# A change to a kernel

A Trainium2 kernel in Tile. Each change is traced through the code before it is run; then its result is given, and at the end why.

## The inputs

From the reference program:

~~~python
kernel_name = 'mk_seq_postln_d4_jaxref_r4_6b13e6'
~~~

The reference program's inputs, by name, type and shape:

~~~text
L0_attn_x: float32 [2, 1024, 1024]
L0_attn_Wqk_w: float32 [256, 1024]
L0_attn_Wqk_b: float32 [256]
L0_attn_Wv_w: float32 [128, 1024]
L0_attn_Wv_b: float32 [128]
L0_attn_Wo_w: float32 [1024, 128]
L0_attn_Wo_b: float32 [1024]
L0_ffn_up: float32 [16, 64, 256]
L0_ffn_down: float32 [16, 256, 64]
L0_ffn_perm: int32 [1024]
L1_attn_conv_w: float32 [3, 1024, 768]
L1_attn_conv_b: float32 [768]
L1_attn_wq: float32 [256, 16, 64]
L1_attn_bq: float32 [16, 64]
L1_attn_wk: float32 [256, 16, 64]
L1_attn_bk: float32 [16, 64]
L1_attn_wv: float32 [256, 16, 64]
L1_attn_bv: float32 [16, 64]
L1_attn_wo: float32 [16, 64, 256]
L1_attn_bo: float32 [256]
L1_attn_proj_w: float32 [256, 1024]
L1_attn_proj_b: float32 [1024]
L1_ffn_weight: float32 [1024, 1024]
L1_ffn_bias: float32 [1024]
L1_ffn_gate_w: float32 [8, 1024]
L1_ffn_in_channel_scale: float32 [8, 1024]
L1_ffn_out_channel_scale: float32 [8, 1024]
L2_attn_in_proj_w: float32 [1024, 4096]
L2_attn_conv_w: float32 [2048, 4]
L2_attn_conv_b: float32 [2048]
L2_attn_x_proj_w: float32 [96, 2048]
L2_attn_dt_proj_w: float32 [2048, 64]
L2_attn_dt_bias: float32 [2048]
L2_attn_A_log: float32 [2048, 16]
L2_attn_D_param: float32 [2048]
L2_attn_out_proj_w: float32 [1024, 2048]
L2_attn_dt_ln_w: float32 [64]
L2_attn_B_ln_w: float32 [16]
L2_attn_C_ln_w: float32 [16]
L2_ffn_w_packed: int32 [1024, 512]
L2_ffn_w_scales: float32 [1024, 8]
L2_ffn_perm: int32 [1024]
L2_ffn_bias: float32 [1024]
L3_attn_Wqkv: float32 [1024, 768]
L3_attn_bqkv: float32 [768]
L3_attn_Wo: float32 [256, 1024]
L3_attn_bo: float32 [1024]
L3_ffn_base_W: float32 [1024, 1024]
L3_ffn_base_b: float32 [1024]
L3_ffn_router_W: float32 [15, 1024]
L3_ffn_router_b: float32 [15]
L3_ffn_A: float32 [8, 16, 1024]
L3_ffn_B: float32 [8, 1024, 16]
L3_ffn_expert_map: int32 [15]
~~~

## The kernel

This version passes the check below. Parts that the changes do not touch are left out, as marked.

~~~python
import math
from contextlib import ExitStack
import concourse.bass as bass
import concourse.tile as tile
from concourse import mybir
from concourse.masks import make_identity
F = mybir.dt.float32
I = mybir.dt.int32
R = mybir.dt.float32r
AF = mybir.ActivationFunctionType
ALU = mybir.AluOpType
AX = mybir.AxisListType
PSUM = bass.MemoryType.PSUM
DRAM = bass.MemoryType.DRAM
P = 128
B = 2
S = 1024
D = 1024
NT = S // P
KD = D // P
HALF = 512
class Net:
    def __init__(self, ctx, tc, ins, out):
        self.tc, self.nc, self.i, self.out = tc, tc.nc, ins, out
        nc = self.nc
        self.const = ctx.enter_context(tc.tile_pool(name="const", bufs=1))
        self.wp = ctx.enter_context(tc.tile_pool(name="wp", bufs=10))
        self.bp = ctx.enter_context(tc.tile_pool(name="bp", bufs=2))
        self.sp = ctx.enter_context(tc.tile_pool(name="sp", bufs=3))
        self.pp = ctx.enter_context(tc.tile_pool(name="pp", bufs=8, space=PSUM))
        self.dp = ctx.enter_context(tc.tile_pool(name="dp", bufs=1, space=DRAM))
        self.count = 0
        self.evacs = 0
        c = self.const
        self.x = c.tile([P, NT, D], F, name="x")
        self.xT = c.tile([P, KD, S + 2], F, name="xT")
        nc.gpsimd.memset(self.xT[:, :, 0:1], 0.0)
        nc.gpsimd.memset(self.xT[:, :, S + 1 : S + 2], 0.0)
        self.ident = c.tile([P, P], F, name="ident")
        make_identity(nc, self.ident)
        self.eps5 = c.tile([P, 1], F, name="eps5")
        nc.gpsimd.memset(self.eps5, 1e-5)
        self.eps6 = c.tile([P, 1], F, name="eps6")
        nc.gpsimd.memset(self.eps6, 1e-6)
    def nm(self, s):
        self.count += 1
        return f"{s}_{self.count}"
    def ps(self):
        return self.pp.tile([P, HALF], F, tag="ps", name=self.nm("ps"))
    def small(self, shape, tag, dtype=F):
        return self.sp.tile(shape, dtype, tag=tag, name=self.nm(tag))
    def w(self, src=None, rows=P):
        t = self.wp.tile([P, 1024], F, tag="w", name=self.nm("w"))
        if src is not None:
            n = src.shape[-1]
            self.nc.sync.dma_start(t[:rows, :n], src)
        return t
    def param(self, pool, name, shape, dtype=F):
        t = pool.tile(shape, dtype, name=self.nm(name))
        self.nc.sync.dma_start(t, self.i[name])
        return t
    def row(self, name):
        t = self.bp.tile([P, D], F, tag="row", name=self.nm("row"))
        self.nc.sync.dma_start(t, self.i[name].partition_broadcast(P))
        return t
    def evac(self, out, in_):
        self.evacs += 1
        if self.evacs % 2:
            self.nc.vector.tensor_copy(out, in_)
        else:
            self.nc.scalar.copy(out, in_)
    def mm(self, out, pairs):
        n = len(pairs)
        for j, (lhsT, rhs) in enumerate(pairs):
            self.nc.tensor.matmul(out, lhsT, rhs, start=j == 0, stop=j == n - 1)
    def xcols(self, k, t0, n):
        return self.xT[:, k, 1 + t0 : 1 + t0 + n]
    def load_x(self, b):
        for tt in range(NT):
            self.nc.sync.dma_start(self.x[:, tt, :], self.i["x"][b, tt * P : (tt + 1) * P, :])
            self.to_xT(tt)
    def to_xT(self, tt):
        nc = self.nc
        for g in range(2):
            p = self.ps()
            for j in range(4):
                k = 4 * g + j
                nc.tensor.transpose(p[:, j * P : (j + 1) * P], self.x[:, tt, k * P : (k + 1) * P], self.ident)
            self.evac(
                self.xT[:, 4 * g : 4 * g + 4, 1 + tt * P : 1 + (tt + 1) * P],
                p.rearrange("p (k t) -> p k t", k=4),
            )
    def add_row(self, row):
        for tt in range(NT):
            self.nc.gpsimd.tensor_tensor(self.x[:, tt, :], self.x[:, tt, :], row, ALU.add)
    def add_x(self, tt, half, p):
        xs = self.x[:, tt, half * HALF : (half + 1) * HALF]
        self.nc.vector.tensor_tensor(xs, xs, p, ALU.add)
    def ln(self, tt):
        nc = self.nc
        st = self.small([P, 2, 6], "st")
        for h in range(2):
            nc.vector.bn_stats(st[:, h, :], self.x[:, tt, h * HALF : (h + 1) * HALF])
        mv = self.small([P, 2], "mv")
        nc.vector.bn_aggr(mv, st.rearrange("p a b -> p (a b)"))
        sd = self.small([P, 1], "sd")
        nc.scalar.activation(sd, mv[:, 1:2], AF.Sqrt, bias=self.eps5)
        rs = self.small([P, 1], "rs")
        nc.vector.reciprocal(rs, sd)
        nc.vector.tensor_scalar(self.x[:, tt, :], self.x[:, tt, :], mv[:, 0:1], rs, ALU.subtract, ALU.mult)
    def softmax_rows(self, t, shape, tag):
        nc = self.nc
        p, a, n = shape
        m = self.small([p, a], tag + "m")
        nc.vector.tensor_reduce(m, t, AX.X, ALU.max)
        nc.vector.tensor_tensor(t, t, m.unsqueeze(2).to_broadcast(shape), ALU.subtract)
        nc.scalar.activation(t, t, AF.Exp)
        s = self.small([p, a], tag + "s")
        nc.vector.tensor_reduce(s, t, AX.X, ALU.add)
        r = self.small([p, a], tag + "r")
        nc.vector.reciprocal(r, s)
        nc.vector.tensor_tensor(t, t, r.unsqueeze(2).to_broadcast(shape), ALU.mult)
    def l0_attn(self, b):
# ... lines 124 to 126 left out
        row = self.row("l0_bo")
        self.add_row(row)
        with self.tc.tile_pool(name=self.nm("l0a"), bufs=1) as lp, self.tc.tile_pool(name=self.nm("l0pt"), bufs=2) as ptp:
            bias = self.param(lp, "l0_bqkv", [P, 3])
            qT = lp.tile([P, 2, S], F, name=self.nm("qT"))
            kT = lp.tile([P, 2, S], F, name=self.nm("kT"))
            v = lp.tile([P, NT, 8, 32], F, name=self.nm("v"))
            ao = lp.tile([P, NT, P], F, name=self.nm("ao"))
# ... lines 135 to 138 left out
            nmax = [lp.tile([P, P], F, name=self.nm("nmax")) for _ in range(4)]
            for t in nmax:
                nc.gpsimd.memset(t, 0.0)
            for th in range(2):
                ts = slice(th * HALF, (th + 1) * HALF)
                for s, dst in ((0, qT), (1, kT), (2, v)):
# ... lines 145 to 148 left out
                    st = ptp.tile([P, HALF], F, tag="st", bufs=4, name=self.nm("st"))
# ... lines 150 to 161 left out
            for th in range(2):
# ... lines 163 to 186 left out
                for g in range(2):
                    po = self.ps()
                    for kt in range(NT):
# ... lines 190 to 199 left out
                        pt = ptp.tile([P, 4, HALF], F, tag="pt", bufs=3, name=self.nm("pt"))
# ... lines 201 to 210 left out
                    oT = ptp.tile([P, HALF], F, tag="oT", name=self.nm("oT"))
# ... lines 212 to 218 left out
                    on = ptp.tile([P, 16, 16], F, tag="on", name=self.nm("on"))
# ... lines 220 to 231 left out
                for tt in range(4 * th, 4 * th + 4):
                    p = self.ps()
                    nc.tensor.transpose(p[:, :P], ao[:, tt, :], self.ident)
                    aoT = ptp.tile([P, P], F, tag="aoT", name=self.nm("aoT"))
# ... lines 236 to 242 left out
    def l0_ffn(self, b):
# ... lines 244 to 246 left out
        xd = self.dp.tile([D, S], F, name=self.nm("xd"))
        yd = self.dp.tile([D, S], F, name=self.nm("yd"))
        with self.tc.tile_pool(name=self.nm("l0f"), bufs=1) as lp, self.tc.tile_pool(name=self.nm("l0g"), bufs=2) as gp:
# ... lines 250 to 252 left out
            for j in range(KD):
                t = lp.tile([P, S], F, tag="t", bufs=9, name=self.nm("t"))
# ... lines 255 to 257 left out
                o = gp.tile([P, S], F, tag="o", name=self.nm("o"))
                for th in range(2):
                    po = self.ps()
                    gl = gp.tile([P, 2, 2, HALF], F, tag="g", bufs=3, name=self.nm("g"))
# ... lines 262 to 292 left out
            for k in range(KD):
                t = lp.tile([P, S], F, tag="t", bufs=9, name=self.nm("t"))
# ... lines 295 to 306 left out
    def l1_attn(self, b):
        nc, i = self.nc, self.i
        row = self.row("l1_projb")
        self.add_row(row)
        with self.tc.tile_pool(name=self.nm("l1a"), bufs=1) as lp, self.tc.tile_pool(name=self.nm("l1s"), bufs=2) as spool:
# ... lines 312 to 315 left out
            mask = lp.tile([P, P], F, name=self.nm("mask"))
# ... lines 317 to 321 left out
            qkv = lp.tile([P, 6, S], F, name=self.nm("qkv"))
# ... lines 323 to 337 left out
            for th in range(2):
                ts = slice(th * HALF, (th + 1) * HALF)
                qh = lp.tile([P, 8, HALF], F, tag="qh", name=self.nm("qh"))
                kh = lp.tile([P, 8, HALF], F, tag="kh", name=self.nm("kh"))
                vh = lp.tile([P, 4, D], F, tag="vh", name=self.nm("vh"))
# ... lines 343 to 387 left out
                o2 = spool.tile([P, 2, HALF], F, tag="o2", bufs=1, name=self.nm("o2"))
# ... lines 389 to 412 left out
    def l1_softmax(self, p, mask, spool):
        nc = self.nc
        s = spool.tile([P, 4, P], F, tag="s", bufs=4, name=self.nm("s"))
# ... lines 416 to 418 left out
        nm = self.small([P, 4], "l1m")
        nc.vector.tensor_reduce(nm, s, AX.X, ALU.max, negate=True)
# ... lines 421 to 431 left out
        pt = spool.tile([P, HALF], F, tag="pt", bufs=4, name=self.nm("pt"))
        nc.vector.tensor_copy(pt, p)
        return pt
    def l1_ffn(self, b):
        nc, i = self.nc, self.i
        row = self.row("l1_fb")
        self.add_row(row)
        with self.tc.tile_pool(name=self.nm("l1f"), bufs=1) as lp, self.tc.tile_pool(name=self.nm("l1t"), bufs=2) as tp:
# ... lines 440 to 442 left out
            ws = lp.tile([P, KD, D], R, name=self.nm("ws"))
# ... lines 444 to 449 left out
            rt = lp.tile([P, NT, 8], F, name=self.nm("rt"))
            nc.vector.tensor_copy(rt, p[:, :64].rearrange("p (t e) -> p t e", e=8))
            self.softmax_rows(rt, [P, NT, 8], "l1f")
            rT = lp.tile([8, S], F, name=self.nm("rT"))
# ... lines 454 to 458 left out
            for th in range(2):
                hi = lp.tile([P, KD, HALF], R, tag="hi", name=self.nm("hi"))
                lo = lp.tile([P, KD, HALF], R, tag="lo", name=self.nm("lo"))
                for k in range(KD):
                    p = self.ps()
                    nc.tensor.matmul(
                        p, ics[:, k * P : (k + 1) * P], rT[:, th * HALF : (th + 1) * HALF], start=True, stop=True
                    )
                    xs = self.xcols(k, th * HALF, HALF)
                    nc.vector.tensor_tensor(xs, xs, p, ALU.mult)
                    nc.scalar.copy(hi[:, k, :], xs)
                    nc.vector.tensor_tensor(lo[:, k, :], xs, hi[:, k, :].bitcast(F), ALU.subtract)
                for q in range(4):
                    tt = 4 * th + q
                    for nh in range(2):
                        ns = slice(nh * HALF, (nh + 1) * HALF)
                        p = self.ps()
                        nc.tensor.matmul(p, rT[:, tt * P : (tt + 1) * P], ocs[:, ns], start=True, stop=True)
                        os = tp.tile([P, HALF], F, tag="os", name=self.nm("os"))
                        nc.scalar.copy(os, p)
                        p = self.ps()
                        self.mm(
                            p, [(t[:, k, q * P : (q + 1) * P], ws[:, k, ns]) for k in range(KD) for t in (hi, lo)]
                        )
                        nc.vector.tensor_tensor(os, os, p, ALU.mult)
                        self.add_x(tt, nh, os)
                    self.ln(tt)
                    self.to_xT(tt)
    def l2_attn(self, b):
        nc, i = self.nc, self.i
        NCH, N, R, T = 16, 16, 64, 256
        bcd = self.dp.tile([2 * N, S], F, name=self.nm("bcd"))
        with (
            self.tc.tile_pool(name=self.nm("l2a"), bufs=1) as lp,
            self.tc.tile_pool(name=self.nm("l2bc"), bufs=9) as bcp,
            self.tc.tile_pool(name=self.nm("l2t"), bufs=2) as tp,
        ):
            cw = self.param(lp, "l2_convw", [P, NCH, 4])
            cb = self.param(lp, "l2_convb", [P, NCH])
            dtb = self.param(lp, "l2_dtb", [P, NCH])
            dpar = self.param(lp, "l2_D", [P, NCH])
            A = self.param(lp, "l2_Alog", [P, NCH, N])
            nc.scalar.activation(A, A, AF.Exp)
            nc.vector.tensor_scalar(A, A, -1.0, None, ALU.mult)
            lnw = lp.tile([P, R + 2 * N], F, name=self.nm("lnw"))
            nc.sync.dma_start(lnw, i["l2_lnw"].partition_broadcast(P))
            hist = lp.tile([P, NCH, 3], F, name=self.nm("hist"))
            nc.gpsimd.memset(hist, 0.0)
            hst = lp.tile([P, NCH, N], F, name=self.nm("hst"))
            nc.gpsimd.memset(hst, 0.0)
            for u in range(2):
                u0 = u * HALF
                xc = lp.tile([P, NCH, HALF], F, tag="xc", name=self.nm("xc"))
                for c in range(NCH):
                    w = self.w(i["l2_in"][c])
                    p = self.ps()
                    self.mm(p, [(w[:, k * P : (k + 1) * P], self.xcols(k, u0, HALF)) for k in range(KD)])
                    xp = tp.tile([P, HALF + 3], F, tag="xp", name=self.nm("xp"))
                    nc.gpsimd.tensor_copy(xp[:, 0:3], hist[:, c, :])
                    nc.scalar.copy(xp[:, 3:], p)
                    nc.gpsimd.tensor_copy(hist[:, c, :], xp[:, HALF:])
                    acc = xc[:, c, :]
                    nc.vector.tensor_scalar(
                        acc, xp[:, 0:HALF], cw[:, c, 0:1], cb[:, c : c + 1], ALU.mult, ALU.add
                    )
                    for k in range(1, 4):
                        nc.vector.scalar_tensor_tensor(
                            acc, xp[:, k : k + HALF], cw[:, c, k : k + 1], acc, ALU.mult, ALU.add
                        )
                    nc.scalar.activation(acc, acc, AF.Silu)
                wx = [self.w(i["l2_xp"][j]) for j in range(2)]
                pT = self.ps()
                NF = R + 2 * N
                for tt in range(4):
                    p = self.ps()
                    self.mm(
                        p[:, :NF],
                        [
                            (xc[:, c, tt * P : (tt + 1) * P], wx[c // 8][:, (c % 8) * NF : (c % 8 + 1) * NF])
                            for c in range(NCH)
                        ],
                    )
                    pn = tp.tile([P, NF], F, tag="pn", name=self.nm("pn"))
                    nc.scalar.activation(pn, p[:, :NF], AF.Square)
                    ss = self.small([P, 3], "ss")
                    for j, (lo, n) in enumerate(((0, R), (R, N), (R + N, N))):
                        nc.vector.tensor_reduce(ss[:, j : j + 1], pn[:, lo : lo + n], AX.X, ALU.add)
                    nc.scalar.activation(ss[:, 0:1], ss[:, 0:1], AF.Sqrt, bias=self.eps6, scale=1.0 / R)
                    last = nc.scalar.activation(ss[:, 1:3], ss[:, 1:3], AF.Sqrt, bias=self.eps6, scale=1.0 / N)
                    rr = self.small([P, 3], "rr")
                    nc.vector.reciprocal(rr, ss)
                    for j, (lo, n) in enumerate(((0, R), (R, N), (R + N, N))):
                        nc.vector.scalar_tensor_tensor(
                            pn[:, lo : lo + n], p[:, lo : lo + n], rr[:, j : j + 1], lnw[:, lo : lo + n], ALU.mult, ALU.mult
                        )
                    nc.tensor.transpose(pT[:NF, tt * P : (tt + 1) * P], pn, self.ident)
                dbc = lp.tile([NF, HALF], F, tag="dbc", name=self.nm("dbc"))
                nc.vector.tensor_copy(dbc, pT[:NF, :])
                nc.gpsimd.dma_start(bcd[:, u0 : u0 + HALF], dbc[R:NF, :])
                wd = [self.w(i["l2_dtw"][j], R) for j in range(2)]
                with self.tc.issue_after(last.ins):
                    table = nc.scalar.preload_act_table_set("natural_log_exp_and_others")
                for s in range(2):
                    l0 = s * T
                    t0 = u0 + l0
                    bc = []
                    for j in range(8):
                        t = bcp.tile([P, 4, T], F, tag="bc", name=self.nm("bc"))
                        nc.gpsimd.dma_start(t, bcd[4 * j : 4 * j + 4, t0 : t0 + T].partition_broadcast(P))
                        bc.append(t)
                    for c in range(NCH):
                        self.l2_chunk(
                            c, t0, xc[:, c, l0 : l0 + T], dbc[0:R, l0 : l0 + T], wd, bc, hst, A, dtb, dpar, tp, table
                        )
                for nh in range(2):
                    acc = [self.ps() for _ in range(4)]
                    for c2 in range(NCH // 2):
                        w = self.w(i["l2_out"][nh, c2])
                        for cc in range(2):
                            c = 2 * c2 + cc
                            for tt in range(4):
                                nc.tensor.matmul(
                                    acc[tt],
                                    xc[:, c, tt * P : (tt + 1) * P],
                                    w[:, cc * HALF : (cc + 1) * HALF],
                                    start=c == 0,
                                    stop=c == NCH - 1,
                                )
                    for tt in range(4):
                        self.add_x(4 * u + tt, nh, acc[tt])
                for tt in range(4):
                    self.ln(4 * u + tt)
                    self.to_xT(4 * u + tt)
    def l2_chunk(self, c, t0, xc, dtr, wd, bc, hst, A, dtb, dpar, tp, table):
        nc, i = self.nc, self.i
        T, R = 256, 64
        def tmp(tag, bufs=1):
            return tp.tile([P, T], F, tag=tag, bufs=bufs, name=self.nm(tag))
        p = self.ps()
        nc.tensor.matmul(p[:, :T], wd[c // 8][:R, (c % 8) * P : (c % 8 + 1) * P], dtr, start=True, stop=True)
        e = tmp("e")
        with self.tc.issue_after(table.ins):
            nc.scalar.activation(e, p[:, :T], AF.Abs, bias=dtb[:, c : c + 1])
        nc.scalar.activation(e, e, AF.Exp, scale=-1.0)
        dt = tmp("dt", 2)
        nc.vector.tensor_scalar(dt, p[:, :T], dtb[:, c : c + 1], 0.0, ALU.add, ALU.max)
        one = tmp("one")
        nc.gpsimd.tensor_scalar(one, e, 1.0, None, ALU.add)
        lg = tmp("lg")
        nc.scalar.activation(lg, one, AF.Ln)
        nc.gpsimd.tensor_scalar(one, one, 1.0, None, ALU.subtract)
        nc.gpsimd.tensor_tensor(e, e, one, ALU.subtract)
        nc.gpsimd.tensor_tensor(lg, lg, e, ALU.add)
        nc.vector.tensor_tensor(dt, dt, lg, ALU.add)
        dtx = tmp("dtx", 2)
        nc.vector.tensor_tensor(dtx, dt, xc, ALU.mult)
        w = self.w(i["l2_in"][16 + c])
        pz = self.ps()
        self.mm(pz[:, :T], [(w[:, k * P : (k + 1) * P], self.xcols(k, t0, T)) for k in range(KD)])
        sz = tmp("sz")
        nc.scalar.activation(sz, pz[:, :T], AF.Exp, scale=-1.0)
        nc.vector.tensor_scalar(sz, sz, 3e38, 1.0, ALU.min, ALU.add)
        nc.vector.reciprocal(sz, sz)
        nc.vector.tensor_tensor(sz, sz, pz[:, :T], ALU.mult)
        py = self.ps()
        for j in range(4):
            dA = self.w().rearrange("p (n t) -> p n t", n=4)
            h = self.w().rearrange("p (n t) -> p n t", n=4)
            for n in range(4):
                nc.scalar.activation(dA[:, n, :], dt, AF.Exp, scale=A[:, c, 4 * j + n : 4 * j + n + 1])
            nc.vector.tensor_tensor(h, bc[j], dtx.unsqueeze(1).to_broadcast([P, 4, T]), ALU.mult)
            for n in range(4):
                nc.vector.tensor_tensor_scan(
                    h[:, n, :], dA[:, n, :], h[:, n, :], hst[:, c, 4 * j + n : 4 * j + n + 1], ALU.mult, ALU.add
                )
            nc.gpsimd.tensor_copy(hst[:, c, 4 * j : 4 * j + 4], h[:, :, T - 1])
            nc.vector.tensor_tensor(dA, h, bc[4 + j], ALU.mult)
            for n in range(4):
                nc.tensor.matmul(
                    py[:, :T], self.ident, dA[:, n, :], start=j == 0 and n == 0, stop=j == 3 and n == 3
                )
        nc.vector.scalar_tensor_tensor(xc, xc, dpar[:, c : c + 1], py[:, :T], ALU.mult, ALU.add)
        nc.vector.tensor_tensor(xc, xc, sz, ALU.mult)
    def l2_dequant(self):
        nc, i = self.nc, self.i
        self.wq = self.dp.tile([D, D], F, name="wq")
        with self.tc.tile_pool(name="deq", bufs=1) as lp:
            idx = self.param(lp, "l2_perm", [P, 4, 2], I)
            for c in range(4):
                sc = self.w()
                for g in range(2):
                    nc.sync.dma_start(
                        sc[64 * g : 64 * g + 64, :], i["l2_scales"][2 * c + g].partition_broadcast(64)
                    )
                pk = lp.tile([P, D], I, tag="pk", name=self.nm("pk"))
                nc.sync.dma_start(pk, i["l2_packed"][c * P : (c + 1) * P, :])
                for s in range(2):
                    q = lp.tile([P, D], I, tag="q", name=self.nm("q"))
                    if s == 0:
                        nc.vector.tensor_scalar(q, pk, 15, None, ALU.bitwise_and)
                    else:
                        nc.vector.tensor_scalar(q, pk, 4, 15, ALU.logical_shift_right, ALU.bitwise_and)
                    f = self.w()
                    nc.vector.scalar_tensor_tensor(f, q, 8.0, sc, ALU.subtract, ALU.mult)
                    nc.gpsimd.indirect_dma_start(
                        out=self.wq[:],
                        out_offset=bass.IndirectOffsetOnAxis(ap=idx[:, c, s : s + 1], axis=0),
                        in_=f,
                        in_offset=None,
                    )
    def l2_ffn(self, b):
        row = self.row("l2_fb")
        self.add_row(row)
        wt = [self.w(self.wq[k * P : (k + 1) * P, :]) for k in range(KD)]
        for tt in range(NT):
            for nh in range(2):
                p = self.ps()
                self.mm(p, [(self.xcols(k, tt * P, P), wt[k][:, nh * HALF : (nh + 1) * HALF]) for k in range(KD)])
                self.add_x(tt, nh, p)
            self.ln(tt)
            self.to_xT(tt)
    def l3_attn(self, b):
        nc, i = self.nc, self.i
        row = self.row("l3_bo")
        self.add_row(row)
        wt = [self.w(i["l3_wqkv"][k]) for k in range(KD)]
        with self.tc.tile_pool(name=self.nm("l3a"), bufs=1) as lp, self.tc.tile_pool(name=self.nm("l3p"), bufs=2) as tp:
            bqk = self.param(lp, "l3_bqk", [P, 4])
            bv = lp.tile([P, 256], F, name=self.nm("bv"))
            nc.sync.dma_start(bv, i["l3_bv"].partition_broadcast(P))
            qk = lp.tile([P, 4, S], F, name=self.nm("qk"))
            v = lp.tile([P, NT, 256], F, name=self.nm("v"))
# ... lines 691 to 704 left out
            for th in range(2):
                pt = lp.tile([P, NT, HALF], F, tag="pt", bufs=2, name=self.nm("pt"))
                rinv = lp.tile([P, 4], F, tag="rinv", bufs=2, name=self.nm("rinv"))
                for q in range(4):
# ... lines 709 to 722 left out
                    pr = tp.tile([P, S], F, tag="pr", name=self.nm("pr"))
# ... lines 724 to 738 left out
                oT = tp.tile([P, 2, HALF], F, tag="oT", bufs=1, name=self.nm("oT"))
# ... lines 740 to 755 left out
    def l3_ffn(self, b):
        nc, i = self.nc, self.i
        NR = 15
        row = self.row("l3_fb")
        self.add_row(row)
        with self.tc.tile_pool(name=self.nm("l3f"), bufs=1) as lp:
            rw = self.param(lp, "l3_rw", [P, KD, NR])
            rb = lp.tile([P, NR], F, name=self.nm("rb"))
            nc.sync.dma_start(rb, i["l3_rb"].partition_broadcast(P))
            mp = self.param(lp, "l3_map", [NR, 1], I)
            mf = lp.tile([NR, 1], F, name=self.nm("mf"))
            nc.vector.tensor_copy(mf, mp)
            ei = lp.tile([NR, 8, 16], I, name=self.nm("ei"))
            nc.gpsimd.iota(ei, pattern=[[1, 8], [0, 16]], base=0, channel_multiplier=0)
            oh = lp.tile([NR, P], F, name=self.nm("oh"))
            nc.vector.tensor_copy(oh, ei.rearrange("p a b -> p (a b)"))
            nc.vector.tensor_scalar(oh, oh, mf, None, ALU.is_equal)
            before = lp.tile([P, NR, NR], F, name=self.nm("before"))
# ... lines 774 to 781 left out
            pr = lp.tile([P, NT, NR], F, name=self.nm("pr"))
# ... lines 783 to 792 left out
            gt = lp.tile(sh, F, name=self.nm("gt"))
            eq = lp.tile(sh, F, name=self.nm("eq"))
            for tt in range(NT):
                nc.vector.tensor_tensor(gt[:, tt], other[:, tt], own[:, tt], ALU.is_gt)
                nc.vector.tensor_tensor(eq[:, tt], other[:, tt], own[:, tt], ALU.is_equal)
                nc.vector.tensor_tensor(eq[:, tt], eq[:, tt], before, ALU.mult)
                nc.vector.tensor_tensor(gt[:, tt], gt[:, tt], eq[:, tt], ALU.add)
            rank = lp.tile([P, NT, NR], F, name=self.nm("rank"))
            nc.vector.tensor_reduce(rank, gt, AX.X, ALU.add)
            nc.vector.scalar_tensor_tensor(pr, rank, 7.5, pr, ALU.is_lt, ALU.mult)
            prT = lp.tile([NR, S], F, name=self.nm("prT"))
            for th in range(2):
                p = self.ps()
                for j in range(4):
                    nc.tensor.transpose(p[:NR, j * P : (j + 1) * P], pr[:, 4 * th + j, :], self.ident)
                nc.vector.tensor_copy(prT[:, th * HALF : (th + 1) * HALF], p[:NR, :])
            wa = self.w(i["l3_A"])
            hT = lp.tile([P, S], F, name=self.nm("hT"))
            for th in range(2):
                ts = slice(th * HALF, (th + 1) * HALF)
                p = self.ps()
                self.mm(p, [(wa[:, k * P : (k + 1) * P], self.xcols(k, th * HALF, HALF)) for k in range(KD)])
                nc.scalar.mul(hT[:, ts], p, 2.0)
                p = self.ps()
                nc.tensor.matmul(p, oh, prT[:, ts], start=True, stop=True)
                nc.vector.tensor_tensor(hT[:, ts], hT[:, ts], p, ALU.mult)
            wt = [self.w(i["l3_fw"][k]) for k in range(KD)]
            wb = self.w(i["l3_B"])
            for tt in range(NT):
                for nh in range(2):
                    ns = slice(nh * HALF, (nh + 1) * HALF)
                    p = self.ps()
                    self.mm(
                        p,
                        [(self.xcols(k, tt * P, P), wt[k][:, ns]) for k in range(KD)]
                        + [(hT[:, tt * P : (tt + 1) * P], wb[:, ns])],
                    )
                    self.add_x(tt, nh, p)
                self.ln(tt)
                nc.sync.dma_start(self.out[b, tt * P : (tt + 1) * P, :], self.x[:, tt, :])
def net_kernel(tc, ins, out):
    with ExitStack() as ctx:
        net = Net(ctx, tc, ins, out)
        for b in range(B):
            net.load_x(b)
# ... lines 838 to 845 left out
def layouts(g):
    import numpy as np
    c = np.ascontiguousarray
    def rows(w, per):
        k, n = w.shape
        return c(w.reshape(k // (per * P), per, P, n).transpose(0, 2, 1, 3).reshape(-1, P, per * n))
    def cols(v):
        return c(v.reshape(-1, P).T)
    o = {"x": c(g("L0_attn_x"))}
    w = g("L0_attn_Wqk_w").reshape(P, 2, D)
    bias = g("L0_attn_Wqk_b").reshape(P, 2)
# ... lines 857 to 863 left out
    o["l0_perm"] = cols(g("L0_ffn_perm"))
    cw = g("L1_attn_conv_w").reshape(3, KD, P, 6, P)
    o["l1_conv"] = c(cw.transpose(3, 0, 2, 1, 4).reshape(6, 3, P, 1024))
    o["l1_convb"] = cols(g("L1_attn_conv_b"))
    for n in "qkv":
        o[f"l1_w{n}"] = rows(g(f"L1_attn_w{n}").reshape(256, 1024), 1)
    o["l1_bq"] = cols(g("L1_attn_bq").reshape(-1))
    o["l1_bk"] = cols(g("L1_attn_bk").reshape(-1))
    o["l1_bv"] = c(g("L1_attn_bv").reshape(-1))
    o["l1_wo"] = rows(g("L1_attn_wo").reshape(1024, 256), 4)
    o["l1_bo"] = cols(g("L1_attn_bo"))
    o["l1_proj"] = rows(g("L1_attn_proj_w"), 1)
    o["l1_projb"] = c(g("L1_attn_proj_b"))
    o["l1_fw"] = rows(g("L1_ffn_weight").T, 1)
    o["l1_fb"] = c(g("L1_ffn_bias"))
    o["l1_gate"] = rows(g("L1_ffn_gate_w").T, 8)[0].reshape(P, KD, 8)
    o["l1_ics"] = c(g("L1_ffn_in_channel_scale"))
    o["l1_ocs"] = c(g("L1_ffn_out_channel_scale"))
    w = g("L2_attn_in_proj_w").reshape(KD, P, 32, P)
    o["l2_in"] = c(w.transpose(2, 1, 0, 3).reshape(32, P, 1024))
    o["l2_convw"] = c(g("L2_attn_conv_w").reshape(16, P, 4).transpose(1, 0, 2))
    o["l2_convb"] = cols(g("L2_attn_conv_b"))
    o["l2_xp"] = rows(g("L2_attn_x_proj_w").T, 8)
    o["l2_dtw"] = c(g("L2_attn_dt_proj_w").T.reshape(64, 2, 1024).transpose(1, 0, 2))
    o["l2_dtb"] = cols(g("L2_attn_dt_bias"))
    o["l2_Alog"] = c(g("L2_attn_A_log").reshape(16, P, 16).transpose(1, 0, 2))
    o["l2_D"] = cols(g("L2_attn_D_param"))
    w = g("L2_attn_out_proj_w").T.reshape(8, 2, P, 2, HALF)
    o["l2_out"] = c(w.transpose(3, 0, 2, 1, 4).reshape(2, 8, P, 1024))
    o["l2_lnw"] = np.concatenate([g("L2_attn_dt_ln_w"), g("L2_attn_B_ln_w"), g("L2_attn_C_ln_w")])
    o["l2_packed"] = c(g("L2_ffn_w_packed").T)
    o["l2_scales"] = c(g("L2_ffn_w_scales").T)
    o["l2_perm"] = c(g("L2_ffn_perm").reshape(4, P, 2).transpose(1, 0, 2))
    o["l2_fb"] = c(g("L2_ffn_bias"))
    o["l3_wqkv"] = rows(g("L3_attn_Wqkv"), 1)
    o["l3_bqk"] = cols(g("L3_attn_bqkv")[:512])
    o["l3_bv"] = c(g("L3_attn_bqkv")[512:])
    o["l3_wo"] = rows(g("L3_attn_Wo"), 1)
    o["l3_bo"] = c(g("L3_attn_bo"))
    o["l3_fw"] = rows(g("L3_ffn_base_W").T, 1)
    o["l3_fb"] = c(g("L3_ffn_base_b"))
    o["l3_rw"] = rows(g("L3_ffn_router_W").T, 8)[0].reshape(P, KD, 15)
    o["l3_rb"] = c(g("L3_ffn_router_b"))
    o["l3_A"] = rows(g("L3_ffn_A").reshape(P, D).T, 8)[0]
    o["l3_B"] = c(g("L3_ffn_B").transpose(0, 2, 1).reshape(P, 1024))
    o["l3_map"] = c(g("L3_ffn_expert_map").reshape(15, 1))
    return o
def kernel(**inputs):
    import numpy as np
    import concourse.bacc as bacc
    from concourse.bass_utils import run_bass_kernel_spmd
    arrays = layouts(lambda name: np.asarray(inputs[name]))
    nc = bacc.Bacc("TRN2", target_bir_lowering=False, num_devices=1)
    ins = {
        name: nc.dram_tensor(name, a.shape, mybir.dt.from_np(a.dtype), kind="ExternalInput").ap()
        for name, a in arrays.items()
    }
    out = nc.dram_tensor("out", (B, S, D), F, kind="ExternalOutput").ap()
# ... lines 922 to 926 left out
~~~

## The check

Each version is built for the chip and then run in the instruction-level simulator with its race detector on. The run must end, and the outputs must be finite and agree with the reference within bounds. A version can fail by a data race, a semaphore race, a deadlock, NaN or inf, wrong values, a read of memory that it has not written, or a refusal by the build. The simulator fills memory that was never written with NaN and refuses most reads of bytes that still belong to an earlier tile. Tile gives a tile its slot at its first write; tiles of one tag take their slots in the order in which the code first writes them, while other ready work may be reordered; a deadlock over slots is found when the kernel is built.

## Change 1, to the kernel above

~~~diff
--- before.py
+++ after.py
@@ -19,12 +19,13 @@
 NT = S // P
 KD = D // P
 HALF = 512
+WB = 8
 class Net:
     def __init__(self, ctx, tc, ins, out):
         self.tc, self.nc, self.i, self.out = tc, tc.nc, ins, out
         nc = self.nc
         self.const = ctx.enter_context(tc.tile_pool(name="const", bufs=1))
-        self.wp = ctx.enter_context(tc.tile_pool(name="wp", bufs=10))
+        self.wp = ctx.enter_context(tc.tile_pool(name="wp", bufs=WB))
         self.bp = ctx.enter_context(tc.tile_pool(name="bp", bufs=2))
         self.sp = ctx.enter_context(tc.tile_pool(name="sp", bufs=3))
         self.pp = ctx.enter_context(tc.tile_pool(name="pp", bufs=8, space=PSUM))
@@ -42,6 +43,10 @@
         nc.gpsimd.memset(self.eps5, 1e-5)
         self.eps6 = c.tile([P, 1], F, name="eps6")
         nc.gpsimd.memset(self.eps6, 1e-6)
+        self.one = c.tile([P, 1], F, name="one")
+        nc.gpsimd.memset(self.one, 1.0)
+        self.sel = c.tile([P, 4, 32], F, name="sel")
+        nc.sync.dma_start(self.sel, self.i["l2_sel"])
     def nm(self, s):
         self.count += 1
         return f"{s}_{self.count}"
@@ -486,100 +491,164 @@
                     self.to_xT(tt)
     def l2_attn(self, b):
         nc, i = self.nc, self.i
-        NCH, N, R, T = 16, 16, 64, 256
-        bcd = self.dp.tile([2 * N, S], F, name=self.nm("bcd"))
+        NCH, N, NR = 16, 16, 64
+        NF = NR + 2 * N
         with (
             self.tc.tile_pool(name=self.nm("l2a"), bufs=1) as lp,
-            self.tc.tile_pool(name=self.nm("l2bc"), bufs=9) as bcp,
+            self.tc.tile_pool(name=self.nm("l2q"), bufs=3) as qp,
             self.tc.tile_pool(name=self.nm("l2t"), bufs=2) as tp,
         ):
             cw = self.param(lp, "l2_convw", [P, NCH, 4])
             cb = self.param(lp, "l2_convb", [P, NCH])
             dtb = self.param(lp, "l2_dtb", [P, NCH])
             dpar = self.param(lp, "l2_D", [P, NCH])
-            A = self.param(lp, "l2_Alog", [P, NCH, N])
+            A = self.param(lp, "l2_Alog", [P, NCH * N])
             nc.scalar.activation(A, A, AF.Exp)
             nc.vector.tensor_scalar(A, A, -1.0, None, ALU.mult)
-            lnw = lp.tile([P, R + 2 * N], F, name=self.nm("lnw"))
+            lnw = lp.tile([P, NF], F, name=self.nm("lnw"))
             nc.sync.dma_start(lnw, i["l2_lnw"].partition_broadcast(P))
+            wx = lp.tile([P, NCH * NF], F, name=self.nm("wx"))
+            for j in range(2):
+                nc.sync.dma_start(wx[:, j * 8 * NF : (j + 1) * 8 * NF], i["l2_xp"][j])
+            wd = [self.w(i["l2_dtw"][j], NR) for j in range(2)]
             hist = lp.tile([P, NCH, 3], F, name=self.nm("hist"))
             nc.gpsimd.memset(hist, 0.0)
-            hst = lp.tile([P, NCH, N], F, name=self.nm("hst"))
-            nc.gpsimd.memset(hst, 0.0)
-            for u in range(2):
+            hst = lp.tile([P, NCH * N], F, name=self.nm("hst"))
+            def tmp(tag, bufs=2, n=HALF):
+                return tp.tile([P, n], F, tag=tag, bufs=bufs, name=self.nm(tag))
+            def dram(tag, n=HALF):
+                return [self.dp.tile([P, n], F, name=self.nm(tag)) for _ in range(NCH)]
+            xcd, szd, ddd, yd = [[dram(t, n) for _ in range(2)] for t, n in
+                                 (("xcd", HALF), ("szd", HALF), ("ddd", 2 * HALF), ("yd", HALF))]
+            px = {}
+            def l2_in(u, c):
                 u0 = u * HALF
-                xc = lp.tile([P, NCH, HALF], F, tag="xc", name=self.nm("xc"))
-                for c in range(NCH):
-                    w = self.w(i["l2_in"][c])
-                    p = self.ps()
-                    self.mm(p, [(w[:, k * P : (k + 1) * P], self.xcols(k, u0, HALF)) for k in range(KD)])
-                    xp = tp.tile([P, HALF + 3], F, tag="xp", name=self.nm("xp"))
-                    nc.gpsimd.tensor_copy(xp[:, 0:3], hist[:, c, :])
-                    nc.scalar.copy(xp[:, 3:], p)
-                    nc.gpsimd.tensor_copy(hist[:, c, :], xp[:, HALF:])
-                    acc = xc[:, c, :]
-                    nc.vector.tensor_scalar(
-                        acc, xp[:, 0:HALF], cw[:, c, 0:1], cb[:, c : c + 1], ALU.mult, ALU.add
-                    )
-                    for k in range(1, 4):
+                w = self.w(i["l2_in"][c])
+                p = self.ps()
+                self.mm(p, [(w[:, k * P : (k + 1) * P], self.xcols(k, u0, HALF)) for k in range(KD)])
+                xp = tmp("xp", n=HALF + 3)
+                nc.gpsimd.tensor_copy(xp[:, 0:3], hist[:, c, :])
+                nc.scalar.copy(xp[:, 3:], p)
+                nc.gpsimd.tensor_copy(hist[:, c, :], xp[:, HALF:])
+                w = self.w(i["l2_in"][16 + c])
+                p = self.ps()
+                self.mm(p, [(w[:, k * P : (k + 1) * P], self.xcols(k, u0, HALF)) for k in range(KD)])
+                acc = tmp("xo")
+                nc.scalar.activation(acc, xp[:, 0:HALF], AF.Identity, scale=cw[:, c, 0:1], bias=cb[:, c : c + 1])
+                for k in range(1, 4):
+                    nc.vector.scalar_tensor_tensor(
+                        acc, xp[:, k : k + HALF], cw[:, c, k : k + 1], acc, ALU.mult, ALU.add
+                    )
+                nc.scalar.activation(acc, acc, AF.Silu)
+                nc.sync.dma_start(xcd[u][c][:], acc)
+                sz = tmp("zo")
+                nc.scalar.activation(sz, p, AF.Silu)
+                nc.sync.dma_start(szd[u][c][:], sz)
+                if c == 0:
+                    px[u] = self.ps()
+                nc.tensor.matmul(
+                    px[u][:NF, :], wx[:, c * NF : (c + 1) * NF], acc, start=c == 0, stop=c == NCH - 1
+                )
+            def l2_norm(u):
+                raw = tmp("xo")
+                nc.scalar.copy(raw[:NF, :], px[u][:NF, :])
+                p = self.ps()
+                for tt in range(4):
+                    nc.tensor.transpose(
+                        p[:, tt * NF : (tt + 1) * NF], raw[:NF, tt * P : (tt + 1) * P], self.ident[:NF, :NF]
+                    )
+                pT = self.ps()
+                pn = tmp("pn", 1, 4 * NF)
+                nc.scalar.activation(pn, p[:, : 4 * NF], AF.Square)
+                ss = self.small([P, 4, 3], "ss")
+                parts = ((0, NR), (NR, N), (NR + N, N))
+                pnv, pv = [t.rearrange("p (t f) -> p t f", f=NF) for t in (pn, p[:, : 4 * NF])]
+                for j, (lo, n) in enumerate(parts):
+                    nc.vector.tensor_reduce(ss[:, :, j], pnv[:, :, lo : lo + n], AX.X, ALU.add)
+                nc.scalar.activation(ss[:, :, 0:1], ss[:, :, 0:1], AF.Sqrt, bias=self.eps6, scale=1.0 / NR)
+                nc.scalar.activation(ss[:, :, 1:3], ss[:, :, 1:3], AF.Sqrt, bias=self.eps6, scale=1.0 / N)
+                rr = self.small([P, 4, 3], "rr")
+                nc.vector.reciprocal(rr, ss)
+                for tt in range(4):
+                    for j, (lo, n) in enumerate(parts):
                         nc.vector.scalar_tensor_tensor(
-                            acc, xp[:, k : k + HALF], cw[:, c, k : k + 1], acc, ALU.mult, ALU.add
+                            pnv[:, tt, lo : lo + n], pv[:, tt, lo : lo + n], rr[:, tt, j : j + 1],
+                            lnw[:, lo : lo + n], ALU.mult, ALU.mult,
                         )
-                    nc.scalar.activation(acc, acc, AF.Silu)
-                wx = [self.w(i["l2_xp"][j]) for j in range(2)]
-                pT = self.ps()
-                NF = R + 2 * N
-                for tt in range(4):
-                    p = self.ps()
-                    self.mm(
-                        p[:, :NF],
-                        [
-                            (xc[:, c, tt * P : (tt + 1) * P], wx[c // 8][:, (c % 8) * NF : (c % 8 + 1) * NF])
-                            for c in range(NCH)
-                        ],
-                    )
-                    pn = tp.tile([P, NF], F, tag="pn", name=self.nm("pn"))
-                    nc.scalar.activation(pn, p[:, :NF], AF.Square)
-                    ss = self.small([P, 3], "ss")
-                    for j, (lo, n) in enumerate(((0, R), (R, N), (R + N, N))):
-                        nc.vector.tensor_reduce(ss[:, j : j + 1], pn[:, lo : lo + n], AX.X, ALU.add)
-                    nc.scalar.activation(ss[:, 0:1], ss[:, 0:1], AF.Sqrt, bias=self.eps6, scale=1.0 / R)
-                    last = nc.scalar.activation(ss[:, 1:3], ss[:, 1:3], AF.Sqrt, bias=self.eps6, scale=1.0 / N)
-                    rr = self.small([P, 3], "rr")
-                    nc.vector.reciprocal(rr, ss)
-                    for j, (lo, n) in enumerate(((0, R), (R, N), (R + N, N))):
-                        nc.vector.scalar_tensor_tensor(
-                            pn[:, lo : lo + n], p[:, lo : lo + n], rr[:, j : j + 1], lnw[:, lo : lo + n], ALU.mult, ALU.mult
+                    nc.tensor.transpose(pT[:NF, tt * P : (tt + 1) * P], pnv[:, tt, :], self.ident)
+                dbc = tp.tile([NF, HALF], F, tag="dbc", bufs=1, name=self.nm("dbc"))
+                nc.vector.tensor_copy(dbc, pT[:NF, :])
+                bcd = self.dp.tile([2 * N, HALF], F, name=self.nm("bcd"))
+                nc.sync.dma_start(bcd[:], dbc[NR:NF, :])
+                br, cr = tmp("br", 1), tmp("cr", 1)
+                for t, r0 in ((br, 0), (cr, N)):
+                    nc.sync.dma_start(t, bcd[r0 : r0 + N, :].unsqueeze(0).to_broadcast([8, N, HALF]))
+                return dbc, br, cr
+            def l2_dt(u, c, dbc):
+                p = self.ps()
+                nc.tensor.matmul(
+                    p, wd[c // 8][:NR, (c % 8) * P : (c % 8 + 1) * P], dbc[0:NR, :], start=True, stop=True
+                )
+                xc = tmp("xi")
+                nc.sync.dma_start(xc, xcd[u][c][:])
+                e, one, lg = tmp("e", 1), tmp("one", 1), tmp("lg", 1)
+                dd = tmp("dd", n=2 * HALF)
+                dt, dtx = dd[:, 0:HALF], dd[:, HALF:]
+                nc.scalar.activation(e, p, AF.Abs, bias=dtb[:, c : c + 1])
+                nc.scalar.activation(e, e, AF.Exp, scale=-1.0)
+                nc.vector.tensor_scalar(dt, p, dtb[:, c : c + 1], 0.0, ALU.add, ALU.max)
+                nc.scalar.activation(one, e, AF.Identity, bias=self.one)
+                nc.scalar.activation(lg, one, AF.Ln)
+                nc.vector.scalar_tensor_tensor(e, one, 1.0, e, ALU.subtract, ALU.subtract)
+                nc.gpsimd.tensor_tensor(lg, lg, e, ALU.subtract)
+                nc.gpsimd.tensor_tensor(dt, dt, lg, ALU.add)
+                nc.gpsimd.tensor_tensor(dtx, dt, xc, ALU.mult)
+                nc.sync.dma_start(ddd[u][c][:], dd)
+            def l2_scan(u, c, br, cr):
+                xc, sz = tmp("xs"), tmp("zs")
+                nc.sync.dma_start(xc, xcd[u][c][:])
+                nc.sync.dma_start(sz, szd[u][c][:])
+                py = self.ps()
+                rows = ddd[u][c].rearrange("(j q d) t -> q d j t", j=4, q=4)
+                for q in range(4):
+                    dt = qp.tile([P, 4, HALF], F, tag="dt", bufs=2, name=self.nm("dt"))
+                    h = qp.tile([P, 4, HALF], F, tag="h", name=self.nm("h"))
+                    for t, t0 in ((dt, 0), (h, HALF)):
+                        for j in range(4):
+                            nc.sync.dma_start(
+                                t[:, j], rows[q][:, j, t0 : t0 + HALF].unsqueeze(1).to_broadcast([8, N, HALF])
+                            )
+                    nc.gpsimd.tensor_tensor(h, h, br.unsqueeze(1).to_broadcast([P, 4, HALF]), ALU.mult)
+                    g0 = c * 16 + 4 * q
+                    for j in range(4):
+                        dA = self.ps()
+                        nc.scalar.activation(dA, dt[:, j, :], AF.Exp, scale=A[:, g0 + j : g0 + j + 1])
+                        nc.vector.tensor_tensor_scan(
+                            h[:, j, :], dA, h[:, j, :], hst[:, g0 + j : g0 + j + 1] if u else 0.0, ALU.mult, ALU.add
                         )
-                    nc.tensor.transpose(pT[:NF, tt * P : (tt + 1) * P], pn, self.ident)
-                dbc = lp.tile([NF, HALF], F, tag="dbc", name=self.nm("dbc"))
-                nc.vector.tensor_copy(dbc, pT[:NF, :])
-                nc.gpsimd.dma_start(bcd[:, u0 : u0 + HALF], dbc[R:NF, :])
-                wd = [self.w(i["l2_dtw"][j], R) for j in range(2)]
-                with self.tc.issue_after(last.ins):
-                    table = nc.scalar.preload_act_table_set("natural_log_exp_and_others")
-                for s in range(2):
-                    l0 = s * T
-                    t0 = u0 + l0
-                    bc = []
-                    for j in range(8):
-                        t = bcp.tile([P, 4, T], F, tag="bc", name=self.nm("bc"))
-                        nc.gpsimd.dma_start(t, bcd[4 * j : 4 * j + 4, t0 : t0 + T].partition_broadcast(P))
-                        bc.append(t)
-                    for c in range(NCH):
-                        self.l2_chunk(
-                            c, t0, xc[:, c, l0 : l0 + T], dbc[0:R, l0 : l0 + T], wd, bc, hst, A, dtb, dpar, tp, table
-                        )
+                    if u == 0:
+                        nc.scalar.copy(hst[:, g0 : g0 + 4], h[:, :, HALF - 1])
+                    nc.vector.tensor_tensor(h, h, cr.unsqueeze(1).to_broadcast([P, 4, HALF]), ALU.mult)
+                    for j in range(4):
+                        r = slice(32 * j, 32 * j + 32)
+                        nc.tensor.matmul(py[r, :], self.sel[:, q, :], h[:, j, :], start=q == 0, stop=q == 3)
+                nc.vector.scalar_tensor_tensor(xc, xc, dpar[:, c : c + 1], py, ALU.mult, ALU.add)
+                nc.vector.tensor_tensor(xc, xc, sz, ALU.mult)
+                nc.sync.dma_start(yd[u][c][:], xc)
+            def l2_out(u):
                 for nh in range(2):
                     acc = [self.ps() for _ in range(4)]
                     for c2 in range(NCH // 2):
                         w = self.w(i["l2_out"][nh, c2])
+                        y = self.w()
+                        for cc in range(2):
+                            nc.sync.dma_start(y[:, cc * HALF : (cc + 1) * HALF], yd[u][2 * c2 + cc][:])
                         for cc in range(2):
                             c = 2 * c2 + cc
                             for tt in range(4):
                                 nc.tensor.matmul(
                                     acc[tt],
-                                    xc[:, c, tt * P : (tt + 1) * P],
+                                    y[:, cc * HALF + tt * P : cc * HALF + (tt + 1) * P],
                                     w[:, cc * HALF : (cc + 1) * HALF],
                                     start=c == 0,
                                     stop=c == NCH - 1,
@@ -589,56 +658,21 @@
                 for tt in range(4):
                     self.ln(4 * u + tt)
                     self.to_xT(4 * u + tt)
-    def l2_chunk(self, c, t0, xc, dtr, wd, bc, hst, A, dtb, dpar, tp, table):
-        nc, i = self.nc, self.i
-        T, R = 256, 64
-        def tmp(tag, bufs=1):
-            return tp.tile([P, T], F, tag=tag, bufs=bufs, name=self.nm(tag))
-        p = self.ps()
-        nc.tensor.matmul(p[:, :T], wd[c // 8][:R, (c % 8) * P : (c % 8 + 1) * P], dtr, start=True, stop=True)
-        e = tmp("e")
-        with self.tc.issue_after(table.ins):
-            nc.scalar.activation(e, p[:, :T], AF.Abs, bias=dtb[:, c : c + 1])
-        nc.scalar.activation(e, e, AF.Exp, scale=-1.0)
-        dt = tmp("dt", 2)
-        nc.vector.tensor_scalar(dt, p[:, :T], dtb[:, c : c + 1], 0.0, ALU.add, ALU.max)
-        one = tmp("one")
-        nc.gpsimd.tensor_scalar(one, e, 1.0, None, ALU.add)
-        lg = tmp("lg")
-        nc.scalar.activation(lg, one, AF.Ln)
-        nc.gpsimd.tensor_scalar(one, one, 1.0, None, ALU.subtract)
-        nc.gpsimd.tensor_tensor(e, e, one, ALU.subtract)
-        nc.gpsimd.tensor_tensor(lg, lg, e, ALU.add)
-        nc.vector.tensor_tensor(dt, dt, lg, ALU.add)
-        dtx = tmp("dtx", 2)
-        nc.vector.tensor_tensor(dtx, dt, xc, ALU.mult)
-        w = self.w(i["l2_in"][16 + c])
-        pz = self.ps()
-        self.mm(pz[:, :T], [(w[:, k * P : (k + 1) * P], self.xcols(k, t0, T)) for k in range(KD)])
-        sz = tmp("sz")
-        nc.scalar.activation(sz, pz[:, :T], AF.Exp, scale=-1.0)
-        nc.vector.tensor_scalar(sz, sz, 3e38, 1.0, ALU.min, ALU.add)
-        nc.vector.reciprocal(sz, sz)
-        nc.vector.tensor_tensor(sz, sz, pz[:, :T], ALU.mult)
-        py = self.ps()
-        for j in range(4):
-            dA = self.w().rearrange("p (n t) -> p n t", n=4)
-            h = self.w().rearrange("p (n t) -> p n t", n=4)
-            for n in range(4):
-                nc.scalar.activation(dA[:, n, :], dt, AF.Exp, scale=A[:, c, 4 * j + n : 4 * j + n + 1])
-            nc.vector.tensor_tensor(h, bc[j], dtx.unsqueeze(1).to_broadcast([P, 4, T]), ALU.mult)
-            for n in range(4):
-                nc.vector.tensor_tensor_scan(
-                    h[:, n, :], dA[:, n, :], h[:, n, :], hst[:, c, 4 * j + n : 4 * j + n + 1], ALU.mult, ALU.add
-                )
-            nc.gpsimd.tensor_copy(hst[:, c, 4 * j : 4 * j + 4], h[:, :, T - 1])
-            nc.vector.tensor_tensor(dA, h, bc[4 + j], ALU.mult)
-            for n in range(4):
-                nc.tensor.matmul(
-                    py[:, :T], self.ident, dA[:, n, :], start=j == 0 and n == 0, stop=j == 3 and n == 3
-                )
-        nc.vector.scalar_tensor_tensor(xc, xc, dpar[:, c : c + 1], py[:, :T], ALU.mult, ALU.add)
-        nc.vector.tensor_tensor(xc, xc, sz, ALU.mult)
+            for c in range(NCH):
+                l2_in(0, c)
+            nbc = l2_norm(0)
+            for u in range(2):
+                dbc, br, cr = nbc
+                l2_dt(u, 0, dbc)
+                for c in range(NCH):
+                    if c < NCH - 1:
+                        l2_dt(u, c + 1, dbc)
+                    l2_scan(u, c, br, cr)
+                    if u == 0:
+                        l2_in(1, c)
+                if u == 0:
+                    nbc = l2_norm(1)
+                l2_out(u)
     def l2_dequant(self):
         nc, i = self.nc, self.i
         self.wq = self.dp.tile([D, D], F, name="wq")
@@ -886,7 +920,9 @@
     o["l2_xp"] = rows(g("L2_attn_x_proj_w").T, 8)
     o["l2_dtw"] = c(g("L2_attn_dt_proj_w").T.reshape(64, 2, 1024).transpose(1, 0, 2))
     o["l2_dtb"] = cols(g("L2_attn_dt_bias"))
-    o["l2_Alog"] = c(g("L2_attn_A_log").reshape(16, P, 16).transpose(1, 0, 2))
+    o["l2_Alog"] = c(g("L2_attn_A_log").reshape(16, 4, 4, 8, 16).transpose(3, 4, 0, 2, 1).reshape(P, 256))
+    eye = np.eye(32, dtype=np.float32).reshape(4, 8, 32)
+    o["l2_sel"] = c(np.repeat(eye.transpose(1, 0, 2)[:, None], 16, 1).reshape(P, 4, 32))
     o["l2_D"] = cols(g("L2_attn_D_param"))
     w = g("L2_attn_out_proj_w").T.reshape(8, 2, P, 2, HALF)
     o["l2_out"] = c(w.transpose(3, 0, 2, 1, 4).reshape(2, 8, P, 1024))
~~~

### Trace

1. The diff in order.
 - `WB = 8`; pool `wp` goes from 10 to 8 slots of tag "w" (4 KiB each). Every `self.w(...)` in the kernel shares it.
 - New constants `self.one` [P,1] and `self.sel` [P,4,32], the latter loaded from `l2_sel`.
 - `l2_attn`: `bcp` and `xc` go; pool `qp` (tags "dt" 2, "h" 3), DRAM lists `xcd`, `szd`, `ddd`, `yd`, and resident `wx` are added.
 - New helpers `l2_in`, `l2_norm`, `l2_dt`, `l2_scan`, `l2_out`; `l2_chunk` and the `issue_after`/preload pair go.
 - `layouts`: `l2_Alog` becomes [128,256]; `l2_sel` is new.

2. Space. Constants: x 32768, xT 8·1026·4 = 32832, ident 512, sel 512, a few small: about 66.7 KB. `wp` 32768, `bp` 8192, giving about 107.7 KB; `sp` adds about 1 to 2 KB. `qp`: 5·8192 = 40960. `tp`: xp about 4160, xo, zo, xi, xs, zs 4096 each, pn 1536, dbc 2048, br and cr 4096, e/one/lg 6144, dd 8192, about 46.7 KB. `lp`: wx 6144, A 1024, hst 1024, the rest about 1 KB. The total is near 206,000 bytes against about 208 KiB, so about 6 to 7 KB remain. In other phases the const growth is below 1 KiB while `wp` gives back 8 KiB.

3. Index layout of the scan. Is the new partition order consistent? `rows` uses "(j q d) t -> q d j t": DRAM row 32j+8q+d, broadcast to partition p = 16d+n. `l2_Alog` is reshaped (c,j,q,d,n) and transposed to (d,n,c,q,j), so column 16c+4q+j matches `g0 + j`. `sel[16d+n, q, m]` is 1 where m = 8q+d, so `py[32j:32j+32]` receives row 32j+8q+d summed over n. `br` and `cr` repeat N rows eight times, so p = 16d+n holds row n. All agree.

4. PSUM accumulation in `py`: four groups, one per j, are open at once in one bank. Does a `start` at j=1 clear j=0? Each writes 32 partitions at 0, 32, 64 or 96. The Trainium skill, on PSUM, states that the clear covers the bank times the quadrants written and that groups in different quadrants are independent. They stay separate. `px[u]` has a bank to itself, with start at c=0 and stop at c=15.

5. Operands. `gpsimd` operations in `l2_dt` and `l2_scan` take only SBUF tiles (`lg`, `e`, `dt`, `xc`, `h`, `br`); each vector instruction has at most one PSUM tensor (such as `p`, `pv`, `pT`, `dA` or `py`). The 96-partition transposes use `self.ident[:NF, :NF]` and fill 384 of 512 columns. The softplus tail computes (one-1)-e and subtracts it from lg, which equals the old lg + (e-(one-1)).

6. First reads. `hst` is no longer cleared: is it read unwritten? For u=0 the initial value is 0.0 and `nc.scalar.copy(hst[:, g0 : g0 + 4], ...)` writes all 256 columns over c 0..15 and q 0..3; u=1 reads after. `hist` keeps its memset. `xcd[u][c]`, `szd` and `ddd` are written in `l2_in`/`l2_dt` before `l2_scan(u,c)`; for u=1 `l2_in(1,c)` ran during u=0. `dbc[0:NR]` comes whole from `pT[:NF]`. `xcols` for u=1 are read before `l2_out(0)` rewrites only token tiles 0..3.

7. Slots of "w" inside `l2_attn`: `wd` keeps 2 of 8 for the whole layer. `l2_in` uses one at a time and `l2_out` two at a time (`w`, `y`). Six remain, so these turn over. PSUM live tiles: `px[1]`, `py`, one `dA`, plus `p`s; in `l2_out` four `acc`. The eight slots turn over too.

8. `wp` is shared, so the unchanged users must fit 8. `l2_ffn`: `wt = [self.w(...) for k in range(KD)]` holds 8 tiles and asks for no more, so exactly 8 fit. `l2_dequant` holds `sc` and one or two `f`. `l3_attn` takes 8 in `wt`; its later lines are left out, so nothing is concluded there.

9. `l3_ffn` is printed at the point that matters. `wa = self.w(i["l3_A"])` is used for `hT` and is then free. Next:
 `wt = [self.w(i["l3_fw"][k]) for k in range(KD)]`
 `wb = self.w(i["l3_B"])`
 That is 8 + 1 = 9 tiles. Are all nine live at the same time? The loop over tt 0..7 and nh 0..1 makes 16 groups; each reads all of `wt[0..7]` and then `(hT[...], wb[:, ns])`. The first group, tt=0 nh=0, needs `wb` for its closing matmul. The last group, tt=7 nh=1, still reads every `wt`.

10. Slots by hand. First writes go in code order: `wa`'s slot is returned after `hT`, and `wt[0]`..`wt[7]` come to occupy all 8. `wb`'s DMA is its first write and needs a ninth slot. The earliest release among those held is that of a `wt` tile, after its accessor in group 16.

11. Can reordering rescue this? Suppose the `wt` matmuls of later groups run ahead of the `wb` matmuls. Each group's `p` comes from `pp`, 8 slots, and returns only after `self.add_x(tt, nh, p)`, which needs the finished group including `wb`. At most 8 of 16 groups can open, so group 9 never starts and no `wt` tile is released. The cycle is: `wb` load → slot of a `wt` → matmuls of groups 9..16 → PSUM slot → `add_x` of an early group → `wb` matmul → `wb` load. With 10 slots nine tiles fitted.

12. Weighing. The `l2_attn` rewrite closes on layout, quadrants, first writes and operands; the DMA views whose shape is [8,16,512] against [128,512] match in element order, and the Trainium skill does not say whether the builder takes them, a remaining small doubt. The slot cycle in `l3_ffn` follows from printed lines on every schedule and is found while the kernel is built, before any run. The forecast is a deadlock over the "w" slots at `wb`.

Verdict before the run: it deadlocks (chance of passing: 3 in 100).

### Result

The version deadlocked.

~~~text
DeadlockException: Deadlock detected!
Tile row_3814_15410 (needed by I-15411, InstDMACopy from kernel.py::69) is waiting for a slot of tag 'row' of pool 'bp' (bufs=2); all of that tag's slots are held by row_3167_13235, row_3806_15381.
Tile w_3098_12856 (needed by I-12857, InstDMACopy from kernel.py::61) is waiting for a slot of tag 'w' of pool 'wp' (bufs=8); all of that tag's slots are held by w_3090_12840, w_3091_12842, w_3092_12844, w_3093_12846, w_3094_12848, w_3095_12850, w_3096_12852, w_3097_12854.
Tile ps_3123_12990 (needed by I-12991, InstMatmult from kernel.py::80) is waiting for a slot of tag 'ps' of pool 'pp' (bufs=8); all of that tag's slots are held by ps_3099_12858, ps_3100_12869, ps_3105_12891, ps_3106_12902, ps_3111_12924, ps_3112_12935, ps_3117_12957, ps_3118_12968.
If the tiles on a line above must be live at the same time, raise bufs= for their tag or give some of them another tag.
  line 958, in kernel: with tile.TileContext(nc) as tc:
~~~

## Trying a fix

Steps 9 to 11 found this fault: `w_3098` is `wb`, `w_3090` to `w_3097` are `wt`, `ps_3123` is group 9, behind eight open groups. The `row` line is a follow-on. `wb` needs storage outside `wp`; the `l3f` pool supplies it, and `WB = 8` stays.

~~~diff
--- before.py
+++ after.py
@@ -852,5 +852,6 @@
                 nc.vector.tensor_tensor(hT[:, ts], hT[:, ts], p, ALU.mult)
             wt = [self.w(i["l3_fw"][k]) for k in range(KD)]
-            wb = self.w(i["l3_B"])
+            wb = lp.tile([P, D], F, name=self.nm("wb"))
+            nc.sync.dma_start(wb, i["l3_B"])
             for tt in range(NT):
                 for nh in range(2):
~~~

`wb` now has a slot of its own, so its load waits for no `wt` tile; the first group closes, `add_x` returns its PSUM slot, and groups 9 to 16 follow. The eight `wt` tiles fit once `wa` is released after `hT`. The `l3f` pool grows by 4096 bytes, while `wp` had given back 8192. The tight `l2_attn` total is untouched. What remains is a fault of the new scan that the deadlock hid, such as a race or wrong values; this weighs little. Chance of passing: 87 in 100.

The patched version passed the check.

The run confirms that the slot cycle is gone and that nothing behind it fails the check; the patched version was not run on a chip. The patch cures the fault for the check and keeps `WB = 8`. It spends 4096 more bytes in the `l3f` pool, of the 8192 that `wp` had freed. A ninth slot in `wp` would also hold `wb`, but would take 4096 bytes in `l2_attn` too, where by the count of step 2 about 6 to 7 KB remain.

## Why change 1 failed

The deciding rule is that a tile waits for a slot of its tag until a tile that holds one is released; the message shows it, as each line names a tile that waits and the tiles that hold all slots of its tag. Before the change, `bufs=10` left room for the nine "w" tiles that `l3_ffn` keeps live.

On a chip. The build stops while the instructions are being ordered, so no program exists and nothing reaches a chip.

The trace in hindsight. The forecast was right. Steps 9 to 11 decided it, and the message names both waits, for a "w" slot and for a "ps" slot. Step 8 left the hidden lines of `l3_attn` open, and the message names no wait that is shown to lie there. Since the patched version passes with only the storage of `wb` altered, it settles for the check the doubt in step 12 about the [8,16,512] DMA views, and bears out the verdicts of steps 3 to 6 on layout, quadrants, operands and first reads, and of step 2 that the tiles fit. The "row" wait was not forecast.

To carry over. When a change lowers `bufs` of a pool shared by the whole kernel, count the tiles of that tag live at once in every user, including functions the diff does not touch, such as eight `wt` plus one `wb`.
